# A change to a kernel

A Trainium2 kernel in raw Bass. Each change is traced through the code before it is run; then its result is given, and at the end why.

## The inputs

The reference program's inputs, by name, type and shape:

~~~text
x: float32 [8, 128, 128]
ctx_1024: float32 [8, 128, 128]
mask_BxSxS2_ik1: int32 [8, 128, 128]
L0_attn_w_q: float32 [16, 64, 128]
L0_attn_w_k: float32 [16, 64, 128]
L0_attn_w_v: float32 [16, 64, 128]
L0_attn_w_o: float32 [128, 1024]
L0_xattn_Wq: float32 [128, 128]
L0_xattn_bq: float32 [128]
L0_xattn_Wk: float32 [128, 128]
L0_xattn_bk: float32 [128]
L0_xattn_Wv: float32 [128, 128]
L0_xattn_bv: float32 [128]
L0_xattn_Wo: float32 [128, 128]
L0_xattn_bo: float32 [128]
L0_ffn_router_w: float32 [8, 128]
L0_ffn_w_gate: float32 [8, 256, 128]
L0_ffn_w_up: float32 [8, 256, 128]
L0_ffn_w_down: float32 [8, 128, 256]
~~~

## The kernel

This version passes the check below. Parts that the changes do not touch are left out, as marked.

~~~python
from contextlib import ExitStack
import concourse.bass as bass
from concourse import mybir
F32 = mybir.dt.float32
F32R = mybir.dt.float32r
BF16 = mybir.dt.bfloat16
I32 = mybir.dt.int32
ALU = mybir.AluOpType
ACT = mybir.ActivationFunctionType
AX_X = mybir.AxisListType.X
P = 128
EPS = 1e-5
NEG = -1e30
JITTER2 = 0.02
def head_order(H):
    return [[8 * (g // 2) + g % 2 + 2 * i for i in range(4)] for g in range(H // 4)]
def spread(ap, axis, count):
    wide = ap.unsqueeze(axis)
    shape = list(wide.shape)
    shape[axis] = count
    return wide.broadcast_to(shape)
def build_decoder(nc, x, xT, ctxT, mask, wqT, wkT, wvT, woT, cwqT, cwkT, cwvT, cwoT, cbq, cbk, cbv, cbo,
                  parts, routerT, gateT, upT, down, out):
    B, S, D = x.shape
    H, DQ = 16, 64
    HC, DC = 16, 8
    E = routerT.shape[1]
    F = gateT.shape[1] // E
    NG = H // 4
    FB = F // P
    KB = E * FB
    CH = 256
    NCH = B * S // CH
    TB = CH // P
    WP = E * F // B
    GROUPS = head_order(H)
    ORDER = [("s", 0), ("s", 1), ("s", 2), ("c", 0), ("s", 3), ("c", 1), ("c", 2), ("c", 3)]
    CROSS_ONLY = [("c", j) for j in range(4)]
    AT_X2, AT_LOGITS, AT_CAT, AT_OUT = 1, 2, (3, 6), 7
    AT_K_FIRST = (0, 2)
    AT_X2_LAST, AT_LOGITS_LAST = 0, 0
    FILL = {(B, "ccat"): [0], (B, "out"): [1], (B, "x1"): [2], (B, "q"): [3, 4], (B, 0): [5, 6], (B, 1): [7],
            (B, 2): [8], (B, 3): [9], (B, 4): [10, 11], (B + 1, "ccat"): [12, 13], (B + 1, "out"): [14, 15, 16, 17],
            (B + 1, 0): [18, 19]}
    NFILL = 20
    assert sum(FILL.values(), []) == list(range(NFILL))
    def fill(n, place, work):
        for i in FILL.get((n, place), ()) if isinstance(n, int) else ():
            work(i)
    W_PARTS = [(0, slice(0, 512)), (1, slice(0, 512)), (0, slice(512, 1024)), (1, slice(512, 1024)), (2, slice(0, 1024))]
    W_SCALE = (DQ ** -0.5, 1.0, 1.0)
    WIDE = 10
    assert (S, D, H * DQ, HC * DC) == (P, P, 1024, D)
    with ExitStack() as ctx:
        def sb(name, shape, dt=F32):
            return ctx.enter_context(nc.sbuf_tensor(name, shape, dt))
        def sem(name):
            return ctx.enter_context(nc.semaphore(name))
        x_tok = sb("x_tok", [P, B, D])
        xT_all = sb("xT_all", [P, (B + 2) * S])
        ctxT_all = sb("ctxT_all", [P, (B + 2) * S])
        mask_add = sb("mask_add", [P, B, S], BF16)
        raw = sb("raw", [P, 2 * E * F])
        w_raw = raw[:, 0:3 * H * DQ].rearrange("p (a c) -> p a c", a=3)
        gu_raw = raw[:].rearrange("p (a c) -> p a c", a=2)
        w_hi = sb("w_hi", [P, 3, H * DQ], F32R)
# ... lines 67 to 79 left out
        gu_lo = sb("gu_lo", [P, 2, E * F], F32R)
        down_sb = sb("down_sb", [P, KB, D])
        ident = sb("ident", [P, P])
        causal = sb("causal", [P, P], BF16)
# ... lines 84 to 97 left out
        mv1 = sb("mv1", [P, 4])
        x1 = sb("x1", [P, D])
        ctx_cur = sb("ctx_cur", [P, 2 * S])
        ctx_hi = sb("ctx_hi", [P, 2 * S], F32R)
# ... lines 102 to 118 left out
        rsum_c = sb("rsum_c", [P, HC])
        ccat = sb("ccat", [P, HC, DC])
        ccatT = sb("ccatT", [P, S])
        res2 = sb("res2", [P, D])
# ... lines 123 to 135 left out
        NS = 4
        silu = probs_s[:].rearrange("p a h t -> p (a h t)").rearrange("p (a t) -> p a t", a=NS)
        hid = [raw[:].rearrange("p (k t) -> p k t", k=KB), qkT[:].rearrange("p a k t -> p (a k) t")]
        free_s = probsT_s[:].rearrange("p a h t -> p (a h t)")
        acc = free_s[:, 0:2 * TB * D].rearrange("p (c a d) -> p c a d", c=2, a=TB)
        y_out = free_s[:, 2 * TB * D:3 * TB * D].rearrange("p (a d) -> p a d", a=TB)
        keep1, keep2, hot1, hot2, s2 = [
            probs_c[:].rearrange("p a h t -> p (a h t)")[:, i * B * E:(i + 1) * B * E].rearrange("p (b e) -> p b e", b=B)
            for i in range(5)]
        stat3 = sb("stat3", [P, TB, 6])
        mv3 = sb("mv3", [P, TB, 4])
        bank = [ctx.enter_context(nc.psum_tensor(f"bank{i}", [P, 512], F32)) for i in range(8)]
        SA, SB_, SC, TA, TB_, TC, OS, OC = bank
        SCORES = (SA, SB_, SC)
        TURNED = (TA, TB_, TC)
        def q_bank(do_self):
            return SC if do_self else SB_
        def k_banks(first):
            return (OC, OC) if first else (SC, TC)
        Y_BANK = [TA, TB_, OS]
        def gu_bank(i):
            return (OS, TC, SC)[i % 3] if i < NFILL else (SA, SB_, SC, TC)[i % 4]
        ld_xT, ld_xT_rest, ld_wq, ld_wk, ld_wq_rest, ld_wk_rest, ld_wv, ld_cwqk, ld_x, ld_ctx, ld_mask, ld_wo, ld_cw, ld_gu, ld_down = [
            sem(f"ld_{n}") for n in "xT xT_rest wq wk wq_rest wk_rest wv cwqk x ctx mask wo cw gu down".split()]
        cw_ready = sem("cw_ready")
        stored = sem("stored")
        consts = sem("consts")
        mask_set = sem("mask_set")
        ones_set = sem("ones_set")
        w_hi_done = sem("w_hi_done")
        w_lo_done = sem("w_lo_done")
        gu_split = sem("gu_split")
        (x_split, qk_proj, qk_evac, v_proj, v_evac, rec_s, cat_norm, catT_ps, catT_evac, wo_s, res1_done, stat1_done,
         aggr1_done, var1_done, pow1_done, x1_ready) = [sem(n) for n in (
             "x_split qk_proj qk_evac v_proj v_evac rec_s cat_norm catT_ps catT_evac wo_s res1_done stat1_done "
             "aggr1_done var1_done pow1_done x1_ready").split()]
        scored = {k: sem(f"scored_{k}") for k in "sc"}
        maxed = {k: sem(f"maxed_{k}") for k in "sc"}
        exped = {k: sem(f"exped_{k}") for k in "sc"}
        turned = {k: sem(f"turned_{k}") for k in "sc"}
        turned_evac = {k: sem(f"turned_evac_{k}") for k in "sc"}
        mixed = {k: sem(f"mixed_{k}") for k in "sc"}
        (ctx_ready, ctx_copied, mask_ready, ck_proj, cv_proj, ck_evac, cv_evac, x1T_ps, x1T_evac, cq_proj, cq_evac, k_hi_done,
# ... lines 179 to 181 left out
        (ccatT_ps, ccatT_evac, wo_c, res2_done, stat2_done, aggr2_done, var2_done, pow2_done, x2_ready, x2T_ps,
         x2T_evac, logit_ps, logit_evac, x2_split) = [sem(n) for n in (
             "ccatT_ps ccatT_evac wo_c res2_done stat2_done aggr2_done var2_done pow2_done x2_ready x2T_ps "
             "x2T_evac logit_ps logit_evac x2_split").split()]
        (r_step, r_exp_in, r_exp, dense_ready, w_cur_set, acc_set, gated, silued, gate_done, hid_done, down_ps, combined, chained,
         stat3_done, aggr3_done, var3_done, pow3_done, y_ready) = [sem(n) for n in (
             "r_step r_exp_in r_exp dense_ready w_cur_set acc_set gated silued gate_done hid_done down_ps combined chained "
             "stat3_done aggr3_done var3_done pow3_done y_ready").split()]
        def groups(n, do_self):
            return [(k, g, n if k == "s" else n - 1) for k, g in (ORDER if do_self else CROSS_ONLY)]
        def banks(i, do_self):
            return (SCORES[i % 3], TURNED[i % 3]) if do_self else (SCORES[i % 2], TURNED[i % 2])
        def wait(eng, s, value):
            if not isinstance(value, int) or value > 0:
                eng.wait_ge(s, value)
        def wait_apart(eng, *waits):
            waits = [(s, v if isinstance(v, int) else eng.snap(eng.to_reg(v), min_val=0)) for s, v in waits]
            eng.wait_ge(consts, 2)
            for s, v in waits:
                wait(eng, s, v)
        def slots(eng, slot):
            slot(0, 0, True, False, False)
            slot(1, 1, True, True, False)
            with eng.Fori(1, B // 2) as pair:
                slot(pair * 2, 0, True, True, True)
                slot(pair * 2 + 1, 1, True, True, True)
            slot(B, 0, False, True, True)
            slot(B + 1, 1, False, False, True)
# ... lines 210 to 240 left out
        def _(pool):
            def split_x(n):
                wait_apart(pool, (v_proj, 2 * n), (ld_xT if isinstance(n, int) and n == 0 else ld_xT_rest, 16))
                src = xT_all[:, bass.ds(n * S, 2 * S)]
                pool.tensor_copy(x_hi[:], src).then_inc(x_split, 1)
                wait_apart(pool, (x_split, n + 1))
                pool.tensor_tensor(x_lo[:], src, x_hi[:].bitcast(F32), ALU.subtract).then_inc(x_split, 1)
            def split_ctx(n):
                wait_apart(pool, (ck_proj, n), (ld_ctx, 16))
                src = ctxT_all[:, bass.ds(n * S, 2 * S)]
                pool.tensor_copy(ctx_hi[:], src).then_inc(ctx_ready, 1)
                wait_apart(pool, (ctx_ready, n + 1))
                pool.tensor_tensor(ctx_lo[:], src, ctx_hi[:].bitcast(F32), ALU.subtract).then_inc(ctx_ready, 1)
# ... lines 254 to 262 left out
            pool.affine_select(out=ident[:], in_=ident[:], compare_op=ALU.not_equal, fill=1.0,
                               base=0, pattern=[[-1, P]], channel_multiplier=1)
            pool.affine_select(out=causal[:], in_=causal[:], compare_op=ALU.is_ge, fill=NEG,
                               base=0, pattern=[[-1, P]], channel_multiplier=1).then_inc(consts, 1)
            split_x(0)
# ... lines 268 to 277 left out
            def slot(n, odd, do_self, do_cross, do_post):
                m, l = n - 1, n - 2
                if do_cross:
                    pool.wait_ge(x1_ready, m + 1)
                    wait(pool, res2_done, m)
                    pool.tensor_tensor(x1bo[:], x1[:], cbrow[:, 1, :], ALU.add).then_inc(x1bo_done, 1)
                if do_post:
                    pool.wait_ge(var2_done, l + 1)
                    pool.tensor_tensor(mv2[:, 3:4], mv2[:, 2:3], minus_half[:, 0:1], ALU.pow).then_inc(pow2_done, 1)
                if do_self:
# ... lines 288 to 293 left out
                    if odd:
                        split_x(n + 1)
                        split_ctx(n + 1)
                    else:
                        wait_apart(pool, (cv_proj, n))
                        pool.tensor_copy(ctx_cur[:], ctxT_all[:, bass.ds(n * S, 2 * S)]).then_inc(ctx_copied, 2)
# ... lines 300 to 320 left out
        def _(act):
# ... lines 322 to 328 left out
            def exp(kind, g, n):
                masked, probs, nmax = (masked_s, probs_s, nmax_s) if kind == "s" else (masked_c, probs_c, nmax_c)
                act.wait_ge(maxed[kind], NG * n + g + 1)
                wait(act, turned[kind], NG * n + g - 1)
                for i in range(4):
                    last = act.activation(probs[:, g % 2, i, :], masked[:, g % 2, i, :], ACT.Exp, scale=-1.0,
                                          bias=nmax[:, 4 * g + i:4 * g + i + 1])
                last.then_inc(exped[kind], 1)
            def gate(i):
                act.wait_ge(gated, i + 1)
                wait(act, hid_done, i - NS + 1)
                g = gu_bank(i)[:, 0:CH]
                if i < NFILL:
                    act.activation(silu[:, i % NS, :], g, ACT.Tanh, scale=0.5).then_inc(silued, 1)
                else:
                    act.activation(silu[:, i % NS, :], g, ACT.Silu).then_inc(silued, 1)
            def slot(n, odd, do_self, do_cross, do_post):
                m, l = n - 1, n - 2
                def evac_qk(p):
                    act.wait_ge(qk_proj, 4 * n + p + 1)
                    act.copy(qkT[:, :, p, :], (SA, SB_)[p % 2][:].rearrange("p (a c) -> p a c", a=2)).then_inc(qk_evac, 1)
                def evac_x1T():
                    act.wait_ge(x1T_ps, m + 1)
                    act.copy(x1T[:], TB_[:, 0:S]).then_inc(x1T_evac, 1)
                def round_q():
                    if do_cross:
                        act.wait_ge(cq_evac, m + 1)
                        wait(act, stack_q, m)
                        act.activation(q_hi[:], q_f[:], ACT.Copy, scale=part[:, 0:1]).then_inc(q_hi_done, 1)
                def evac_v(c, b):
                    act.wait_ge(v_proj, 2 * n + c + 1)
                    act.copy(v_sb[:, 8 * c:8 * c + 8, 0:DQ], b[:].rearrange("p (h v) -> p h v", v=DQ)).then_inc(v_evac, 1)
                order = groups(n, do_self)
                live = {"s": do_self, "c": do_cross}
                def at(i):
                    if i < len(order) and live[order[i][0]]:
                        exp(*order[i])
                first = isinstance(n, int) and n == 0
                def evac_k(a):
                    wait(act, stack_k, n)
                    if first:
                        act.wait_ge(ld_cw, 128)
                        act.wait_ge(cw_ready, 3)
                    act.wait_ge(ck_proj, n + a + 1)
                    for c in range(2):
                        s = 2 * a + c
                        last = act.activation(k_f[:, s, :], k_banks(first)[a][:, c * 2 * S:(c + 1) * 2 * S], ACT.Identity,
                                              bias=cb[:, 1, s:s + 1])
                    last.then_inc(ck_evac, 1)
                def round_k():
                    act.wait_ge(ck_evac, n + 2)
                    act.activation(k_hi[:], k_f[:], ACT.Copy, scale=part[:, 1:2]).then_inc(k_hi_done, 2)
                if do_self and not odd:
                    evac_qk(0)
                    evac_qk(1)
                    if not first:
                        evac_k(0)
                    evac_qk(2)
                    if not first:
# ... lines 388 to 394 left out
                    evac_qk(7)
                    at(0)
                elif do_cross and odd:
                    at(0)
                    evac_x1T()
                elif do_cross:
                    fill(n, "ccat", gate)
                    fill(n, "out", gate)
                    evac_x1T()
                    fill(n, "x1", gate)
                    round_q()
                    fill(n, "q", gate)
                    at(0)
                elif do_self and odd:
                    at(0)
                if not do_cross and do_post:
                    fill(n, "ccat", gate)
                    fill(n, "out", gate)
                if do_self:
                    wait(act, mixed["s"], NG * n)
                    if first:
                        act.wait_ge(ones_set, 1)
                    evac_v(0, OS)
                    at(1)
                    if odd:
                        round_q()
                    evac_v(1, TC)
                if do_self and not odd and not first:
                    round_k()
                def evac_turned_c(i):
                    if i in range(len(order)) and order[i][0] == "c" and do_cross:
                        g = order[i][1]
                        act.wait_ge(turned["c"], NG * m + g + 1)
                        wait(act, mixed["c"], NG * m + g - 1)
                        act.copy(probsT_c[:, g % 2].rearrange("p h t -> p (h t)"),
                                 banks(i, do_self)[1][:]).then_inc(turned_evac["c"], 1)
                for i in range(len(order) + 1):
                    if do_self:
                        if i >= 2:
                            at(i)
                        evac_turned_c(i - 1)
                    else:
                        at(i + 1)
                        evac_turned_c(i)
                    if i == (AT_X2 + 1 if do_self else AT_X2_LAST) and do_post:
                        act.wait_ge(x2T_ps, l + 1)
                        act.copy(x2T_cur[:], OC[:, 0:S]).then_inc(x2T_evac, 1)
                    if first and i in AT_K_FIRST:
                        evac_k(AT_K_FIRST.index(i))
                        if i == AT_K_FIRST[1]:
                            round_k()
                    fill(n, i, gate)
            slots(act, slot)
            for i in range(NFILL, 2 * KB):
                gate(i)
                if i == NFILL + 11:
                    act.wait_ge(r_exp_in, 1)
                    act.activation(r_a[:, 4:6].rearrange("p a b e -> p (a b e)"),
                                   r_a[:, 0:2].rearrange("p a b e -> p (a b e)"), ACT.Exp).then_inc(r_exp, 1)
            for i in range(2 * KB, NCH * KB):
                gate(i)
        @block.vector
        def _(dve):
            dve.memset(v_sb[:], 1.0)
            dve.memset(cv[:], 1.0).then_inc(ones_set, 1)
            dve.wait_ge(ones_set, 1)
            for done, (i, cols) in enumerate(W_PARTS):
                dve.wait_ge(w_hi_done, done + 1)
                dve.scalar_tensor_tensor(out=w_lo[:, i, cols], in0=w_raw[:, i, cols], scalar=W_SCALE[i],
                                         in1=w_hi[:, i, cols].bitcast(F32), op0=ALU.mult,
                                         op1=ALU.subtract).then_inc(w_lo_done, 1)
            def group_max(kind, g, n, b):
                masked, nmax, add = (masked_s, nmax_s, causal) if kind == "s" else (masked_c, nmax_c, mask_cur)
                waits = [(scored[kind], NG * n + g + 1), (exped[kind], NG * n + g - 1)]
                if kind == "c" and g == 0:
                    waits.append((mask_ready, n + 1))
                wait_apart(dve, *waits)
                for i in range(4):
                    last = dve.tensor_tensor_reduce(
                        out=masked[:, g % 2, i, :], in0=b[:, i * S:(i + 1) * S], in1=add[:], scale=-1.0,
                        scalar=3e38, op0=ALU.add, op1=ALU.min, accum_out=nmax[:, 4 * g + i:4 * g + i + 1])
                last.then_inc(maxed[kind], 1)
            def evac_turned(kind, g, n, b):
                if kind == "c":
                    return
                dve.wait_ge(turned["s"], NG * n + g + 1)
                wait(dve, mixed["s"], NG * n + g - 1)
                dve.tensor_copy(probsT_s[:, g % 2].rearrange("p h t -> p (h t)"), b[:]).then_inc(turned_evac["s"], 1)
            def normalise_s(g, n):
                o = OS[:, 0:4 * (DQ + 1)].rearrange("p (h v) -> p h v", h=4)
                dve.wait_ge(mixed["s"], NG * n + g + 1)
                r = rsum_s[:, 4 * g:4 * g + 4]
                dve.reciprocal(r, o[:, :, DQ]).then_inc(rec_s, 1)
                dve.wait_ge(rec_s, NG * n + g + 1)
                dve.tensor_tensor(cat[:, g], o[:, :, 0:DQ], spread(r, 2, DQ),
                                  ALU.mult).then_inc(cat_norm, 1)
            def evac_catT(a, n):
                dve.wait_ge(catT_ps, 2 * n + a + 1)
                dve.tensor_copy(catT[:, 4 * a:4 * a + 4, :].rearrange("p c t -> p (c t)"), TC[:]).then_inc(catT_evac, 1)
            def statistics(res, stat, mv, sems, n):
                res_done, stat_done, aggr_done, var_done = sems
                dve.wait_ge(res_done, n + 1)
                dve.bn_stats(stat, res).then_inc(stat_done, 1)
                wait_apart(dve, (stat_done, n + 1))
                dve.bn_aggr(mv[:, 0:2], stat).then_inc(aggr_done, 1)
                dve.wait_ge(aggr_done, n + 1)
                dve.tensor_scalar(mv[:, 2:3], mv[:, 1:2], EPS, None, ALU.add).then_inc(var_done, 1)
            def hidden(i):
                c, k = i // KB, i % KB
                dve.wait_ge(silued, i + 1)
                wait(dve, down_ps, (c - 2) * E + k // FB + 1 if c >= 2 else 0)
                b, t = gu_bank(i), silu[:, i % NS, :]
                if i < NFILL:
                    dve.scalar_tensor_tensor(out=t, in0=t, scalar=1.0, in1=b[:, 0:CH], op0=ALU.add,
                                             op1=ALU.mult).then_inc(gate_done, 1)
                    dve.wait_ge(gate_done, i + 1)
                    dve.scalar_tensor_tensor(out=hid[c % 2][:, k, :], in0=t, scalar=0.5, in1=b[:, CH:2 * CH],
                                             op0=ALU.mult, op1=ALU.mult).then_inc(hid_done, 1)
                else:
                    dve.tensor_tensor(hid[c % 2][:, k, :], t, b[:, CH:2 * CH], ALU.mult).then_inc(hid_done, 1)
            def slot(n, odd, do_self, do_cross, do_post):
                m, l = n - 1, n - 2
                order = groups(n, do_self)
                live = {"s": do_self, "c": do_cross}
                def at(i, f):
                    if 0 <= i < len(order) and live[order[i][0]]:
                        f(*order[i], banks(i, do_self)[f is evac_turned])
                def normalise_x2():
                    dve.wait_ge(pow2_done, l + 1)
                    dve.tensor_scalar(x2_cur[:], res2[:], mv2[:, 0:1], mv2[:, 3:4], ALU.subtract,
                                      ALU.mult).then_inc(x2_ready, 1)
                def stack_of_q():
                    dve.wait_ge(q_hi_done, m + 1)
                    wait(dve, scored["c"], NG * m)
                    dve.scalar_tensor_tensor(out=q_stack[:], in0=q_f[:], scalar=part[:, 2:3], in1=q_hi[:].bitcast(F32),
                                             op0=ALU.mult, op1=ALU.add).then_inc(stack_q, 1)
                if odd:
                    at(0, group_max)
                if do_post:
                    dve.wait_ge(ccatT_ps, l + 1)
                    dve.tensor_copy(ccatT[:], TB_[:, 0:S]).then_inc(ccatT_evac, 1)
                    fill(n, "ccat", hidden)
                if odd:
                    at(1, group_max)
                if do_post:
                    dve.wait_ge(wo_c, l + 1)
                    dve.wait_ge(x1bo_done, l + 1)
                    dve.tensor_tensor(res2[:], OC[:, 0:D], x1bo[:], ALU.add).then_inc(res2_done, 1)
                    statistics(res2[:], stat2[:], mv2, (res2_done, stat2_done, aggr2_done, var2_done), l)
                    fill(n, "out", hidden)
                if do_cross:
                    if not do_post:
                        dve.wait_ge(cw_ready, 4)
                    dve.wait_ge(cq_proj, m + 1)
                    dve.tensor_tensor(q_f[:], q_bank(do_self)[:].rearrange("p (s t) -> p s t", s=4), spread(cbq_sb[:], 2, S),
                                      ALU.add).then_inc(cq_evac, 1)
                fill(n, "x1", hidden)
                if do_cross and odd:
                    dve.wait_ge(cv_proj, m + 2)
                    dve.wait_ge(ld_cw, 128)
                    wait(dve, mixed["c"], NG * m)
                    for a in range(2):
                        last = dve.tensor_tensor(cv[:, a * HC:(a + 1) * HC, 0:DC],
                                                 TB_[:, a * D:(a + 1) * D].rearrange("p (h v) -> p h v", v=DC),
                                                 cbrow[:, 0, :].rearrange("p (h v) -> p h v", v=DC), ALU.add)
                    last.then_inc(cv_evac, 2)
                if do_self and not odd:
                    at(0, group_max)
                    at(1, group_max)
                if do_cross:
                    stack_of_q()
                if not do_self:
                    normalise_x2()
                if not do_self:
                    at(0, group_max)
                    at(1, group_max)
                fill(n, "q", hidden)
                for i in range(len(order) + 1):
                    at(i, evac_turned)
                    at(i + 2, group_max)
                    if i == AT_X2 - 1 and do_post and do_self:
                        normalise_x2()
                    if i >= 1 and order[i - 1][0] == "s" and do_self:
                        normalise_s(order[i - 1][1], n)
                    if i in AT_CAT and do_self:
                        evac_catT(AT_CAT.index(i), n)
                    if i < len(order):
                        fill(n, i, hidden)
                    if i == (AT_LOGITS if do_self else AT_LOGITS_LAST) and do_post:
                        dve.wait_ge(logit_ps, l + 1)
                        dve.tensor_copy(logits[:, bass.ds(l, 1), :].rearrange("p a e -> p (a e)"),
                                        OC[:, 0:E]).then_inc(logit_evac, 1)
                if do_self and not odd:
                    dve.wait_ge(k_hi_done, n + 2)
                    wait(dve, scored["c"], NG * n)
                    dve.scalar_tensor_tensor(out=k_stack[:], in0=k_f[:], scalar=part[:, 3:4], in1=k_hi[:].bitcast(F32),
                                             op0=ALU.mult, op1=ALU.add).then_inc(stack_k, 2)
                if do_self:
                    dve.wait_ge(wo_s, n + 1)
                    dve.wait_ge(ld_x, 16)
                    dve.tensor_tensor(res1[:], OS[:, 0:D], x_tok[:, bass.ds(n, 1), :].rearrange("p a d -> p (a d)"),
                                      ALU.add).then_inc(res1_done, 1)
                    statistics(res1[:], stat1[:], mv1, (res1_done, stat1_done, aggr1_done, var1_done), n)
                if do_cross:
                    o = OC[:, 0:HC * (DC + 1)].rearrange("p (h v) -> p h v", h=HC)
                    dve.wait_ge(mixed["c"], NG * m + NG)
                    dve.reciprocal(rsum_c[:], o[:, :, DC]).then_inc(rec_c, 1)
                    dve.wait_ge(rec_c, m + 1)
                    dve.tensor_tensor(ccat[:], o[:, :, 0:DC], spread(rsum_c[:], 2, DC),
                                      ALU.mult).then_inc(ccat_norm, 1)
                fill(n, len(order), hidden)
                if do_self:
                    dve.wait_ge(pow1_done, n + 1)
                    wait(dve, x1T_ps, n)
                    wait(dve, x1bo_done, n)
                    dve.tensor_scalar(x1[:], res1[:], mv1[:, 0:1], mv1[:, 3:4], ALU.subtract,
                                      ALU.mult).then_inc(x1_ready, 1)
            slots(dve, slot)
            steps = [0]
            def step(ins):
                steps[0] += 1
                ins.then_inc(r_step, 1)
                two, third = (steps[0] - 1) // 3, (steps[0] - 1) % 3
                if third < 2 and NFILL + 2 * two + third < 2 * KB:
                    hidden(NFILL + 2 * two + third)
                dve.wait_ge(r_step, steps[0])
            s = logits[:]
            m1, i1, z1, z2 = (r_m[:, i, :] for i in range(4))
            d1, d2, t, u, e1, e2 = (r_a[:, i] for i in range(6))
            def wide(v):
                return spread(v, 2, E)
            tt = dve.tensor_tensor
            dve.wait_ge(logit_evac, B)
            def one_hot(dst, scores, top):
                step(tt(dst, scores, wide(top), ALU.is_equal))
                step(tt(dst, dst, pos[:], ALU.mult))
                step(dve.tensor_reduce(i1, dst, AX_X, ALU.min))
                step(tt(dst, pos[:], wide(i1), ALU.is_equal))
            def far(dst, diff, top):
                step(dve.scalar_tensor_tensor(out=dst, in0=s, scalar=-1.0, in1=s, op0=ALU.mult, op1=ALU.max))
                step(tt(dst, dst, wide(top), ALU.max))
                step(dve.scalar_tensor_tensor(out=dst, in0=dst, scalar=-JITTER2, in1=diff, op0=ALU.mult,
                                              op1=ALU.is_le))
            step(dve.tensor_reduce(m1, s, AX_X, ALU.max))
            step(tt(d1, s, wide(m1), ALU.subtract))
            one_hot(hot1[:], s, m1)
            far(keep1[:], d1, m1)
            step(dve.scalar_tensor_tensor(out=s2[:], in0=hot1[:], scalar=NEG, in1=s, op0=ALU.mult, op1=ALU.add))
            step(dve.tensor_reduce(z1, s2[:], AX_X, ALU.max))
            step(tt(d2, s, wide(z1), ALU.subtract))
            far(keep2[:], d2, z1)
# ... lines 646 to 658 left out
            def combine(c, e):
# ... lines 660 to 663 left out
                for tb in range(TB):
                    b = c * TB + tb
                    if e == 0:
                        wait(dve, y_ready, b - 2 * TB + 1)
                    else:
                        dve.wait_ge(combined, (ce - 1) * TB + tb + 1)
                    dve.scalar_tensor_tensor(out=acc[:, c % 2, tb, :], in0=Y_BANK[ce % 3][:, tb * P:(tb + 1) * P],
                                             scalar=dense_w[:, b, e:e + 1],
                                             in1=x2_all[:, b, :] if e == 0 else acc[:, c % 2, tb, :],
                                             op0=ALU.mult, op1=ALU.add).then_inc(combined, 1)
            def statistics_of_y(c, tb):
                b = c * TB + tb
                dve.wait_ge(combined, (c * E + E - 1) * TB + tb + 1)
                dve.bn_stats(stat3[:, tb, :], acc[:, c % 2, tb, :]).then_inc(stat3_done, 1)
                dve.wait_ge(stat3_done, b + 1)
                dve.bn_aggr(mv3[:, tb, 0:2], stat3[:, tb, :]).then_inc(aggr3_done, 1)
                dve.wait_ge(aggr3_done, b + 1)
                dve.tensor_scalar(mv3[:, tb, 2:3], mv3[:, tb, 1:2], EPS, None, ALU.add).then_inc(var3_done, 1)
            def normalise_y(c, tb):
                b = c * TB + tb
                dve.wait_ge(pow3_done, b + 1)
                wait(dve, stored, 16 * TB * c)
                dve.tensor_scalar(y_out[:, tb, :], acc[:, c % 2, tb, :], mv3[:, tb, 0:1], mv3[:, tb, 3:4],
                                  ALU.subtract, ALU.mult).then_inc(y_ready, 1)
            for c in range(NCH + 1):
                for e in range(E if c < NCH else 3):
                    if c + e:
                        if e == 0:
                            combine(c - 1, E - 1)
                        elif c < NCH:
                            combine(c, e - 1)
                    if c + 2 < NCH:
                        for fb in range(FB):
                            hidden((c + 2) * KB + e * FB + fb)
                    if c and e == 1:
                        for tb in range(TB):
                            statistics_of_y(c - 1, tb)
                    if c and e == 2:
                        for tb in range(TB):
                            normalise_y(c - 1, tb)
        @block.tensor
        def _(pe):
            def split_product(dst, w, xs, start=True):
                (wh, wl), (xh, xl) = w, xs
                pe.matmul(dst, wh, xh, start=start, stop=False)
                pe.matmul(dst, wh, xl, start=False, stop=False)
                return pe.matmul(dst, wl, xh, start=False, stop=True)
            def gate_up(i):
                c, k = i // KB, i % KB
                b = gu_bank(i)
                if k == 0:
                    pe.wait_ge(x2_split, 2 * TB * (c + 1))
                    if c == 0:
                        pe.wait_ge(gu_split, 2 * B)
                wait(pe, hid_done, i - 2 if i < NFILL else i - 3)
                toks = slice(c * CH, (c + 1) * CH)
                cols = slice(k * P, (k + 1) * P)
                for a in range(2):
                    last = split_product(b[:, a * CH:(a + 1) * CH], (gu_hi[:, a, cols], gu_lo[:, a, cols]),
                                         (x2T_hi[:, toks], x2T_lo[:, toks]))
                last.then_inc(gated, 1)
            def keep_warm(times):
                for _ in range(times):
                    pe.matmul(OC[:], x_hi[:, 0:S], w_hi[:, 2, 0:512], start=True, stop=True)
            def score_s(g, n, half, b):
                if not half and g < 2:
                    pe.wait_ge(qk_evac, 4 * n + 7 + g)
                for i, h in enumerate(GROUPS[g]):
                    rows, toks = slice(64 * (h % 2), 64 * (h % 2) + 64), slice(half * S, (half + 1) * S)
                    last = pe.matmul(b[:, i * S:(i + 1) * S], qkT[rows, 0, h // 2, toks], qkT[rows, 1, h // 2, toks],
                                     start=True, stop=True)
                last.then_inc(scored["s"], 1)
            def score_c(j, m, half, b):
                if j == 0:
                    pe.wait_ge(stack_q, m + 1)
                    pe.wait_ge(stack_k, m + 2 - half)
                rows = slice(32 * j, 32 * j + 32)
                for i in range(4):
                    last = pe.matmul(b[:, i * S:(i + 1) * S], q_stack[rows, i, :],
                                     k_stack[rows, i, half * S:(half + 1) * S], start=True, stop=True)
                last.then_inc(scored["c"], 1)
            def turn(kind, g, n, b):
                probs = probs_s if kind == "s" else probs_c
                pe.wait_ge(exped[kind], NG * n + g + 1)
                for i in range(4):
                    last = pe.transpose(b[:, i * S:(i + 1) * S], probs[:, g % 2, i, :], ident[:])
                last.then_inc(turned[kind], 1)
            def mix_s(g, n):
                pe.wait_ge(turned_evac["s"], NG * n + g + 1)
                if g == 0:
                    pe.wait_ge(v_evac, 2 * n + 2)
                else:
                    pe.wait_ge(cat_norm, NG * n + g)
                for i, h in enumerate(GROUPS[g]):
                    last = pe.matmul(OS[:, i * (DQ + 1):(i + 1) * (DQ + 1)], probsT_s[:, g % 2, i, :], v_sb[:, h, :],
                                     start=True, stop=True)
                last.then_inc(mixed["s"], 1)
            def mix_c(j, m, half):
                pe.wait_ge(turned_evac["c"], NG * m + j + 1)
                for i in range(4):
                    h = 4 * j + i
                    last = pe.matmul(OC[:, h * (DC + 1):(h + WIDE) * (DC + 1)], probsT_c[:, j % 2, i, :],
                                     cv[:, half * HC + h:half * HC + h + WIDE, :].rearrange("p h v -> p (h v)"),
                                     start=True, stop=True)
                last.then_inc(mixed["c"], 1)
            def turn_cat(a, n):
                pe.wait_ge(cat_norm, NG * n + 2 * a + 2)
                for i in range(4):
                    g, half = 2 * a + i // 2, i % 2
                    last = pe.transpose(TC[:, i * P:(i + 1) * P],
                                        cat[:, g, 2 * half:2 * half + 2, :].rearrange("p h v -> p (h v)"), ident[:])
                last.then_inc(catT_ps, 1)
            def slot(n, odd, do_self, do_cross, do_post):
                m, l = n - 1, n - 2
                first = isinstance(n, int) and n == 0
                def project_qk(p):
                    b = (SA, SB_)[p % 2]
                    if p == 0:
                        pe.wait_ge(x_split, n + 2)
                        if first:
                            pe.wait_ge(consts, 2)
                    if first and p in (0, 4):
                        pe.wait_ge(w_lo_done, 2 if p == 0 else 4)
                    if p >= 2:
                        pe.wait_ge(qk_evac, 4 * n + p - 1)
                    cols = slice(p * P, (p + 1) * P)
                    for a in range(2):
                        last = split_product(b[:, a * 2 * S:(a + 1) * 2 * S], (w_hi[:, a, cols], w_lo[:, a, cols]),
                                             (x_hi[:], x_lo[:]))
                    last.then_inc(qk_proj, 1)
                def project_v(c):
                    b = (OS, TC)[c]
                    if first:
                        pe.wait_ge(w_lo_done, 5)
                    if c == 0:
                        wait(pe, res1_done, n)
                    elif not odd and not first:
                        pe.wait_ge(ck_evac, n + 2)
                    cols, toks = slice(c * 512, (c + 1) * 512), slice(odd * S, (odd + 1) * S)
                    pe.matmul(b[:], x_hi[:, toks], w_hi[:, 2, cols], start=True, stop=False)
                    pe.matmul(b[:], x_hi[:, toks], w_lo[:, 2, cols], start=False, stop=False)
                    pe.matmul(b[:], x_lo[:, toks], w_hi[:, 2, cols], start=False, stop=True).then_inc(v_proj, 1)
                def turn_ccat():
                    pe.wait_ge(ccat_norm, l + 1)
                    pe.transpose(TB_[:, 0:S], ccat[:].rearrange("p h v -> p (h v)"), ident[:]).then_inc(ccatT_ps, 1)
                def project_out_c():
                    pe.wait_ge(ccatT_evac, l + 1)
                    pe.matmul(OC[:, 0:D], ccatT[:], cwo_sb[:], start=True, stop=True).then_inc(wo_c, 1)
                def turn_x1():
                    pe.wait_ge(x1_ready, m + 1)
                    if do_post:
                        pe.wait_ge(ccatT_evac, l + 1)
                    pe.transpose(TB_[:, 0:S], x1[:], ident[:]).then_inc(x1T_ps, 1)
                def turn_x2():
                    pe.wait_ge(x2_ready, l + 1)
                    pe.transpose(OC[:, 0:S], x2_cur[:], ident[:]).then_inc(x2T_ps, 1)
                def project_kc(a):
                    b = k_banks(first)[a]
                    if first and a:
                        pe.wait_ge(ck_evac, 1)
                    pe.wait_ge(ctx_ready, n + 2)
                    if first:
                        pe.wait_ge(cw_ready, 2)
                    for c in range(2):
                        s = 2 * a + c
                        last = split_product(b[:, c * 2 * S:(c + 1) * 2 * S], (cwk_hi[:, s, :], cwk_lo[:, s, :]),
                                             (ctx_hi[:], ctx_lo[:]))
                    last.then_inc(ck_proj, 1)
                def project_vc():
                    pe.wait_ge(x1T_evac, m + 1)
                    pe.wait_ge(ctx_copied, m + 2)
                    for a in range(2):
                        last = pe.matmul(TB_[:, a * D:(a + 1) * D], ctx_cur[:, a * S:(a + 1) * S], cwv_sb[:], start=True,
                                         stop=True)
                    last.then_inc(cv_proj, 2)
                def project_qc():
                    pe.wait_ge(x1T_evac, m + 1)
                    if do_self and not odd:
                        pe.wait_ge(ck_evac, n + 1)
                    for s in range(4):
                        last = pe.matmul(q_bank(do_self)[:, s * S:(s + 1) * S], cwq_sb[:, s, :], x1T[:], start=True, stop=True)
                    last.then_inc(cq_proj, 1)
                order = groups(n, do_self)
                live = {"s": do_self, "c": do_cross}
                def score(i):
                    if i < len(order):
                        kind, g, row = order[i]
                        if i == (2 if do_self else 1) and do_cross:
                            pe.wait_ge(cq_evac, m + 1)
                        if do_cross and not do_self and i >= 2:
                            pe.wait_ge(maxed["c"], NG * m + i - 1)
                        if live[kind]:
                            (score_s if kind == "s" else score_c)(g, row, odd if kind == "s" else 1 - odd,
                                                                  banks(i, do_self)[0])
                if not odd:
                    if do_self:
                        project_qk(0)
                        project_qk(1)
                        if not first:
                            project_kc(0)
                    if do_post:
                        turn_ccat()
                        fill(n, "ccat", gate_up)
                    if do_self:
                        project_qk(2)
                        if not first:
                            project_kc(1)
                    if do_post:
                        project_out_c()
                        fill(n, "out", gate_up)
                    if do_self:
                        project_qk(3)
                    if do_cross:
                        turn_x1()
                        fill(n, "x1", gate_up)
                    if do_self:
                        project_qk(4)
                    if do_cross:
                        project_qc()
                        fill(n, "q", gate_up)
                    if do_self:
                        project_qk(5)
# ... lines 886 to 889 left out
                    if do_self:
                        project_v(0)
                        project_v(1)
                else:
                    score(0)
                    score(1)
                    if do_post:
                        turn_ccat()
                        fill(n, "ccat", gate_up)
                    if do_self:
                        project_v(0)
                    if do_post:
                        project_out_c()
                        fill(n, "out", gate_up)
                    if do_cross:
                        turn_x1()
# ... lines 906 to 910 left out
                for i in range(len(order) + 1):
# ... lines 912 to 927 left out
                    if i >= 1 and live[order[i - 1][0]]:
# ... lines 929 to 931 left out
                        if kind == "s":
                            mix_s(g, row)
                        else:
                            mix_c(g, row, 1 - odd)
                    if i in AT_CAT and do_self:
                        turn_cat(AT_CAT.index(i), n)
                    if i == (AT_X2 if do_self else AT_X2_LAST) and do_post:
                        turn_x2()
                    fill(n, i, gate_up)
                    if i == (AT_LOGITS if do_self else AT_LOGITS_LAST) and do_post:
                        pe.wait_ge(x2T_evac, l + 1)
                        pe.matmul(OC[:, 0:E], x2T_cur[:], router_sb[:], start=True, stop=True).then_inc(logit_ps, 1)
                    if i == AT_OUT and do_self:
# ... lines 945 to 947 left out
                        for k in range(2 * NG):
                            last = pe.matmul(OS[:, 0:D], catT[:, k, :], wo_sb[:, k, :], start=(k == 0),
                                             stop=(k == 2 * NG - 1))
                        last.then_inc(wo_s, 1)
            slots(pe, slot)
            def down_product(c, e):
                ce = c * E + e
                pe.wait_ge(hid_done, (ce + 1) * FB)
                wait(pe, combined, TB * (ce - 2))
                for tb in range(TB):
                    for fb in range(FB):
                        last = pe.matmul(Y_BANK[ce % 3][:, tb * P:(tb + 1) * P],
                                         hid[c % 2][:, e * FB + fb, tb * P:(tb + 1) * P], down_sb[:, e * FB + fb, :],
                                         start=(fb == 0), stop=(fb == FB - 1))
                last.then_inc(down_ps, 1)
# ... lines 963 to 971 left out
def kernel(**inputs):
# ... lines 973 to 976 left out
    B, S, D = a["x"].shape
    w_o = a["L0_attn_w_o"]
    H, DQ, _ = a["L0_attn_w_q"].shape
    E, F, _ = a["L0_ffn_w_gate"].shape
# ... lines 981 to 1012 left out
    args = [nc.dram_tensor(f"in_{k}", v.shape, mybir.dt.from_np(v.dtype), kind="ExternalInput").ap()
            for k, v in laid.items()]
    out = nc.dram_tensor("out_0", (B, S, D), F32, kind="ExternalOutput").ap()
# ... lines 1016 to 1019 left out
~~~

## The check

Each version is built for the chip and then run in the instruction-level simulator with its race detector on. The run must end, and the outputs must be finite and agree with the reference within bounds. A version can fail by a data race, a semaphore race, a deadlock, NaN or inf, wrong values, a read of memory that it has not written, or a refusal by the build. The simulator fills memory that was never written with NaN and refuses most reads of bytes that still belong to an earlier tile.

## Change 1, to the kernel above

~~~diff
--- before.py
+++ after.py
@@ -39,10 +39,10 @@
     AT_X2, AT_LOGITS, AT_CAT, AT_OUT = 1, 2, (3, 6), 7
     AT_K_FIRST = (0, 2)
     AT_X2_LAST, AT_LOGITS_LAST = 0, 0
-    FILL = {(B, "ccat"): [0], (B, "out"): [1], (B, "x1"): [2], (B, "q"): [3, 4], (B, 0): [5, 6], (B, 1): [7],
-            (B, 2): [8], (B, 3): [9], (B, 4): [10, 11], (B + 1, "ccat"): [12, 13], (B + 1, "out"): [14, 15, 16, 17],
-            (B + 1, 0): [18, 19]}
-    NFILL = 20
+    FILL = {(B, "start"): [0, 1], (B, "ccat"): [2], (B, "out"): [3], (B, "x1"): [4], (B, "q"): [5], (B, 0): [6, 7],
+            (B, 1): [8], (B, 2): [9], (B, 3): [10], (B, 4): [11, 12, 13], (B + 1, "ccat"): [14],
+            (B + 1, "out"): [15, 16, 17, 18], (B + 1, 0): [19, 20]}
+    NFILL = 21
     assert sum(FILL.values(), []) == list(range(NFILL))
     def fill(n, place, work):
         for i in FILL.get((n, place), ()) if isinstance(n, int) else ():
@@ -154,7 +154,7 @@
             return (OC, OC) if first else (SC, TC)
         Y_BANK = [TA, TB_, OS]
         def gu_bank(i):
-            return (OS, TC, SC)[i % 3] if i < NFILL else (SA, SB_, SC, TC)[i % 4]
+            return (TC, SC, OS)[i % 3] if i < NFILL else (SA, SB_, SC, TC)[i % 4]
         ld_xT, ld_xT_rest, ld_wq, ld_wk, ld_wq_rest, ld_wk_rest, ld_wv, ld_cwqk, ld_x, ld_ctx, ld_mask, ld_wo, ld_cw, ld_gu, ld_down = [
             sem(f"ld_{n}") for n in "xT xT_rest wq wk wq_rest wk_rest wv cwqk x ctx mask wo cw gu down".split()]
         cw_ready = sem("cw_ready")
@@ -363,6 +363,7 @@
                 def at(i):
                     if i < len(order) and live[order[i][0]]:
                         exp(*order[i])
+                fill(n, "start", gate)
                 first = isinstance(n, int) and n == 0
                 def evac_k(a):
                     wait(act, stack_k, n)
@@ -447,7 +448,7 @@
             slots(act, slot)
             for i in range(NFILL, 2 * KB):
                 gate(i)
-                if i == NFILL + 11:
+                if i == min(NFILL + 11, 2 * KB - 1):
                     act.wait_ge(r_exp_in, 1)
                     act.activation(r_a[:, 4:6].rearrange("p a b e -> p (a b e)"),
                                    r_a[:, 0:2].rearrange("p a b e -> p (a b e)"), ACT.Exp).then_inc(r_exp, 1)
@@ -528,6 +529,7 @@
                     wait(dve, scored["c"], NG * m)
                     dve.scalar_tensor_tensor(out=q_stack[:], in0=q_f[:], scalar=part[:, 2:3], in1=q_hi[:].bitcast(F32),
                                              op0=ALU.mult, op1=ALU.add).then_inc(stack_q, 1)
+                fill(n, "start", hidden)
                 if odd:
                     at(0, group_max)
                 if do_post:
@@ -570,8 +572,8 @@
                     at(1, group_max)
                 fill(n, "q", hidden)
                 for i in range(len(order) + 1):
+                    at(i + 2, group_max)
                     at(i, evac_turned)
-                    at(i + 2, group_max)
                     if i == AT_X2 - 1 and do_post and do_self:
                         normalise_x2()
                     if i >= 1 and order[i - 1][0] == "s" and do_self:
@@ -711,11 +713,13 @@
             def gate_up(i):
                 c, k = i // KB, i % KB
                 b = gu_bank(i)
+                if i == 2:
+                    pe.wait_ge(res1_done, B)
                 if k == 0:
                     pe.wait_ge(x2_split, 2 * TB * (c + 1))
                     if c == 0:
                         pe.wait_ge(gu_split, 2 * B)
-                wait(pe, hid_done, i - 2 if i < NFILL else i - 3)
+                wait(pe, hid_done, max([j + 1 for j in range(i) if gu_bank(j) is b], default=0))
                 toks = slice(c * CH, (c + 1) * CH)
                 cols = slice(k * P, (k + 1) * P)
                 for a in range(2):
@@ -855,6 +859,7 @@
                         if live[kind]:
                             (score_s if kind == "s" else score_c)(g, row, odd if kind == "s" else 1 - odd,
                                                                   banks(i, do_self)[0])
+                fill(n, "start", gate_up)
                 if not odd:
                     if do_self:
                         project_qk(0)
~~~

### Trace

1. Hunks in order.
- `FILL`/`NFILL`: adds place `(B, "start")`, shifts indices, 20 becomes 21 filled items.
- `gu_bank`: filled items rotate (TC, SC, OS) instead of (OS, TC, SC).
- ACT: `fill(n, "start", gate)` at slot head (silu, `silued`); the router exp moves to `min(NFILL + 11, 2 * KB - 1)`.
- DVE: `fill(n, "start", hidden)`; in the slot loop `group_max` of i+2 now precedes `evac_turned` of i.
- `gate_up`: `res1_done >= B` at i == 2; the `hid_done` wait is computed from bank identity.
- PE: `fill(n, "start", gate_up)` at slot head.

2. Shapes. `hid[1]` is `qkT`, whose eight p-blocks and two a-blocks of 2*S make 16 blocks of 256, so KB = 16 fits; the old exp index 31 is then the last of `range(20, 32)`. TB = 2. Item 16 is in chunk 1 and waits `x2_split >= 8`, rows 0..3, at (B+1, "out") before and after. With B = 4 row 3 would not exist there yet, so B is at least 6.

3. FILL list. The concatenation is 0,1 | 2 | 3 | 4 | 5 | 6,7 | 8 | 9 | 10 | 11,12,13 | 14 | 15..18 | 19,20, equal to `range(21)`, so the assert holds. Inside `Fori` n is not an int and fill does nothing.

4. Can item 0 be issued at the head of slot B? It waits `x2_split >= 4` (rows 0 and 1, turned by slot 3) and `gu_split >= 2 * B`. The gu_split lines are left out; the printed PE code of slot B before the old place, `turn_ccat`, waits only on slot B-1's `ccat_norm` and releases no weight splitting. `gate(0)` writes silu over `probs_s`; it waits `gated`, which comes after the last `turn("s", ...)` on PE, whose matmuls complete in program order. `hidden(0)` writes `raw` only after `silued`, hence after `gu_split`.

5. Banks at that head. Slot B has do_self false, so `banks` gives SA/SB_ and TA/TB_, `q_bank` is SB_, and TB_ and OC carry the rest: TC, SC, OS are free inside the slot. Leftover readers of slot B-1:
- TC: last DVE reader is `evac_catT(1)` at i=6. PE reads `catT` for `wo_s` at i=7; the wait there is in left-out lines 945-947, and catT cannot be used without it. The ACT read of TC for item 5 is closed by `mix_c`'s `turned_evac["c"]` wait.
- SC: last written by score item 5; its `group_max` precedes `exped`, which `turn` waited for. The q read is closed by `cq_evac` in `score(2)`.
- OS: read by `res1` at the end of DVE's slot B-1. Item 2 is the first in OS and waits `res1_done >= B`, exactly B increments; `wo_s` was already issued, so no cycle.

6. New `hid_done` wait. For i in 3..20 the last j on the same bank is i-3, value i-2, as before. i=21 is SB_: no earlier item, no wait. i=22 SC: j=19, value 20. i=23 TC: j=18, value 19. i=24 SA: none. i=25: j=21, value 22, then i-3 throughout. Are SB_ and SA free at 21 and 24? Their last readers are cross `group_max` of slot B, completed before `exped`, which PE waited on in `turn`; slot B+1 uses only TB_ and OC of the slot banks.

7. Slot B by hand. PE item 3 needs hid 1, item 4 hid 2: both from DVE's start fill. Item 5 needs 3: `hidden(2)` at "ccat". `project_qc` needs `x1T_evac`, on ACT after gates 2 and 3, already gated. DVE `q_f` then gets `cq_proj`; `hidden(4)` follows; ACT `round_q` comes after gate 4, satisfying `stack_of_q`. ACT gate 5 precedes exp 0; DVE takes max 0 and 1, then `hidden(5)`. Loop i=0: items 6, 7 need 4, 5, done at "out" and "x1". Item 8 needs 6, from "q". Items 9, 10 need 7, 8; 11, 12, 13 need 9, 10, 11, from iterations 1, 2, 3. `mix_c(3)` precedes the fill at i=4, so `ccat_norm` is not held by it. ACT's `hid_done` need for gate i is i-3, weaker.

8. Slot B+1. Item 14 needs 12 and 15 needs 13, done in slot B. Item 17 needs 15 (`hidden(14)` at "ccat"); 18 needs 16, from DVE's "out" fill, whose gates are already issued. Items 19, 20 need 17, 18. `normalise_x2` follows "out", before `turn_x2`. No cycle.

9. Does the DVE swap deadlock a self slot? `evac_turned` returns at once for "c", so only items 0, 1, 2, 4 matter. `group_max(i+2)` needs its score. PE issues scores 0 and 1 before the loop; the loop's score call is left out, but every printed line from the mix of i-1 onward has none, so it stands before that mix, or within 929-931. That mix needs evac i-1, made in DVE's previous iteration. Only the mix at PE iteration i+1 needs evac i. The exp side: max of s2, s3, c2 need exps of s0, s1, c0, none dependent on evac i. Item 3 also needs `stack_q`, made earlier in the slot.

10. Did any reader depend on `maxed` implying the earlier evacuation? A TURNED bank is reused three items later, after `mix_s` waited `turned_evac`; `turn_cat(0)` follows `mix_s(2)`. `evac_catT` against `group_max` keeps its order.

11. Tail. The exp index is min(32, 31) = 31, so ACT still issues it. `step` emits hidden 21..31 by step 16, one step earlier than before. Item 20 uses Tanh on ACT and the matching DVE branch, both through NFILL. It now leaves OS in use just before Y: `down_product(0, 2)` writes OS. If PE issues gate_ups through 31 first, item 31 waits hid 28, covering 20; that loop (963-971) is left out. Any call of `keep_warm` on OC is in left-out lines too, and its order against the logits copy cannot be read.

12. Weighing. No printed line yields a cycle or an unordered access. The riskiest new access is the early write of TC, SC and OS at slot B; `res1_done >= B` closes OS, the exped chain closes SC, and the catT wait should close TC. The residual risk is a race in the unseen tail. The forecast is a pass.

Verdict before the run: it passes the check (chance of passing: 83 in 100).

### Result

The version passed the check.

## Why change 1 passed

A near version failed with a data race:

~~~text
PsumBankConflict: PSUM bank conflict (core 0): Activation READ(bank2) and the earlier PE WRITE(bank2) both use PSUM bank 2, partitions 0-31, and nothing orders them: the earlier instruction is PE instruction #1426 and engine Activation is only synchronized with PE instructions through #1407.
Prior Instruction I-3291 :  PE Matmult out=[dt.float32@bank2_set+256:[[512, 128], [1, 256]]] in=[dt.float32r@x2T_hi_set+256:[[1024, 128], [1, 256]], dt.float32r@gu_lo_set+2816:[[4096, 128], [1, 128]]] start_tensor_calc=False stop_tensor_calc=True tile_size=(128, 128) tile_position=(0, 0)  update:S[gated]++1
[cut]
~~~

From that version to this one:

~~~diff
--- before.py
+++ after.py
@@ -449,5 +449,5 @@
             for i in range(NFILL, 2 * KB):
                 gate(i)
-                if i == NFILL + 11:
+                if i == min(NFILL + 11, 2 * KB - 1):
                     act.wait_ge(r_exp_in, 1)
                     act.activation(r_a[:, 4:6].rearrange("p a b e -> p (a b e)"),
@@ -720,5 +720,5 @@
                     if c == 0:
                         pe.wait_ge(gu_split, 2 * B)
-                wait(pe, hid_done, i - 2 if i < NFILL else i - 3)
+                wait(pe, hid_done, max([j + 1 for j in range(i) if gu_bank(j) is b], default=0))
                 toks = slice(c * CH, (c + 1) * CH)
                 cols = slice(k * P, (k + 1) * P)
~~~

The easiest place to break is the hand-over from the three-bank rotation to the four-bank one. With `NFILL = 21`, `gu_bank(19)` is SC by `(TC, SC, OS)[i % 3]`, and `gu_bank(22)` is SC again by `(SA, SB_, SC, TC)[i % 4]`. Item 22 must therefore wait for `hid_done` 20, the end of `hidden(19)`. This version's `max([j + 1 for j in range(i) if gu_bank(j) is b], default=0)` gives exactly 20.

The near version kept `i - 2 if i < NFILL else i - 3`, which gives 19: only items 0 to 18 are finished, so `gate(19)` may still be reading SC. Its message fits. Bank2 is SC; `gu_lo_set+2816` is 2048 + 768, so a = 1 and k = 6; `x2T_hi_set+256` is chunk 1; 16 + 6 is item 22. The Activation read is likely `gate(19)`, whose `gated` wait of 20 stops short of that write.

In the original kernel the same expression was safe: with 20 filled items, item 22 followed item 17 in SC (needs 18, waited 19), and item 23 followed item 19 in TC (needs 20, waited 20).

The rule comes from the code and the message: a bank is refilled only after its last reader. The Trainium skill's PSUM page adds that the hardware does not arbitrate a collision.

The trace in hindsight. The forecast was right. Step 6 decided it: "i=22 SC: j=19, value 20" is the very wait whose shortfall of one broke the near version. Step 12 ranked the early writes at slot B as riskiest, while the near version broke at item 22. Step 4 (gu_split), step 5 (the catT wait), step 9 (the place of the score call) and step 11 (`down_product` into OS, `keep_warm` on OC) rested partly on left-out lines; the pass settles these for the simulator only.

To carry over. When a change moves the point where a PSUM bank rotation switches period, recompute for each item around the switch the last earlier item in the same bank, and check that the wait covers that item's last reader; a fixed distance that held for the old switch point may fall one short.
